# A change to a kernel

A Trainium2 kernel in raw Bass. Each change is traced through the code before it is run; then its result is given, and at the end why.

## The inputs

From the reference program:

~~~python
kernel_name = 'mk_perceiver_d2_seqx_r2_265d1f'
~~~

The reference program's inputs, by name, type and shape:

~~~text
x: float32 [16, 64, 512]
ctx_1024: float32 [16, 512, 512]
mask_1xSxS2_ff0: float32 [1, 64, 512]
mask_1x1xSxS2_fk1: float32 [1, 1, 64, 512]
L0_xattn_kernel_q: float32 [512, 512]
L0_xattn_bias_q: float32 [512]
L0_xattn_kernel_k: float32 [512, 512]
L0_xattn_bias_k: float32 [512]
L0_xattn_kernel_v: float32 [512, 512]
L0_xattn_bias_v: float32 [512]
L0_attn_conv_w: float32 [512, 4]
L0_attn_Wq: float32 [512, 256]
L0_attn_Wkg: float32 [512, 256]
L0_attn_Wv: float32 [512, 512]
L0_attn_Wg: float32 [512, 512]
L0_attn_bg: float32 [512]
L0_attn_Wout: float32 [512, 512]
L0_attn_aug_balance: float32 [256]
L0_ffn_weight: float32 [512, 512]
L0_ffn_bias: float32 [512]
L1_xattn_Wq: float32 [512, 512]
L1_xattn_bq: float32 [512]
L1_xattn_Wk: float32 [512, 512]
L1_xattn_bk: float32 [512]
L1_xattn_Wv: float32 [512, 512]
L1_xattn_bv: float32 [512]
L1_xattn_Wo: float32 [512, 512]
L1_xattn_bo: float32 [512]
L1_attn_Wq: float32 [512, 512]
L1_attn_bq: float32 [512]
L1_attn_Wk: float32 [512, 512]
L1_attn_bk: float32 [512]
L1_attn_Wv: float32 [512, 512]
L1_attn_bv: float32 [512]
L1_ffn_wi: float32 [2048, 512]
L1_ffn_bi: float32 [2048]
L1_ffn_wo: float32 [512, 2048]
L1_ffn_bo: float32 [512]
L1_ffn_lora_A: float32 [8, 16, 512]
L1_ffn_lora_B: float32 [8, 2048, 16]
L1_ffn_gate_w: float32 [8, 512]
L1_ffn_gate_b: float32 [8]
~~~

## The kernel

This version passes the check below. Parts that the changes do not touch are left out, as marked.

~~~python
from contextlib import ExitStack
import concourse.bass as bass
from concourse import mybir
F32 = mybir.dt.float32
F32R = mybir.dt.float32r
I32 = mybir.dt.int32
ALU = mybir.AluOpType
ACT = mybir.ActivationFunctionType
AX = mybir.AxisListType
P = 128
NI, NP, D = 16, 64, 512
NK = 512
C = D // P
KT = NK // P
ROWS = NI * NP
G = ROWS // P
PG = NP // G
N2 = ROWS // 512
EPS = 1e-5
GH, GDK, GDV = 16, 16, 32
GATE_NORM = 16.0
DECAY_CLAMP = 43.0
XH, XD = 16, 32
XPAIRS = XH // 2
FF, E, R = 2048, 8, 16
FT = FF // P
def after(engine, *ticks):
    for sem, value in ticks:
        engine.wait_ge(sem, value)
class Count:
    def __init__(self, sem, amount=1):
        self.sem, self.amount, self.n = sem, amount, 0
    def mark(self, ins):
        ins.then_inc(self.sem, self.amount)
        self.n += 1
        return (self.sem, self.n * self.amount)
    def now(self):
        return (self.sem, self.n * self.amount)
class Steps:
    def __init__(self, sem, per, first=0):
        self.sem, self.per, self.first = sem, per, first
    def mark(self, ins):
        ins.then_inc(self.sem, 1)
    def at(self, i, j=None):
        return (self.sem, i * self.per + self.first + (self.per if j is None else j))
def build(nc, a, out):
    ctx = ExitStack()
    names = [0]
    def sem(name):
        return ctx.enter_context(nc.semaphore(name))
    def sb(stack, name, shape, dt=F32):
        return stack.enter_context(nc.sbuf_tensor(name, shape, dt))
    pe, dve, act, pool, sp = nc.tensor, nc.vector, nc.scalar, nc.gpsimd, nc.sync
    with ctx:
        bank = ctx.enter_context(nc.psum_tensor("bank", [P, 8, 512], F32))
        X = sb(ctx, "X", [P, G, D])
        XT = sb(ctx, "XT", [P, C, ROWS])
        W = sb(ctx, "W", [P, 7, C, D])
        ident = sb(ctx, "ident", [P, P])
        vec = sb(ctx, "vec", [64, P])
        vecT = sb(ctx, "vecT", [P, 64])
        stats = sb(ctx, "stats", [P, G, 6])
        mv = sb(ctx, "mv", [P, G, 2])
        rstd = sb(ctx, "rstd", [P, G])
        half_pow = sb(ctx, "half_pow", [P, G])
        spare = {}
        def open_spare(tag):
            spare["stack"] = ExitStack()
            spare["W"] = sb(spare["stack"], f"W_{tag}", [P, 2, C, D])
        def slot(n):
            return W[:, n, :, :] if n < 7 else spare["W"][:, n - 7, :, :]
        open_spare("early")
        tpe, tdve, tact, tpool = (Count(sem(n)) for n in ("pe_done", "dve_done", "act_done", "pool_done"))
        def load(dst, src, name, engine=None):
            s = Count(sem(f"ld_{name}"), 16)
            return s.mark((engine or sp).dma_start(dst, src))
        def chain(count, engine, ins):
            t = count.mark(ins)
            after(engine, t)
            return t
        def v(ins):
            return chain(tdve, dve, ins)
        x_rows = a["x"].rearrange("i (g p) f -> g i p f", p=PG)
        x_in = [load(X[:, g, :], x_rows[g], f"x_{g}") for g in range(G)]
        def wload(n, name, dram=None, chunks=C, cols=D, lo=0):
            src = a[name] if dram is None else dram
            return load(slot(n)[:, 0:chunks, lo:lo + cols], src.rearrange("(c p) n -> p c n", p=P), f"{name}")
        s_vec = Count(sem("ld_vec"), 16)
# ... lines 89 to 97 left out
        def pcol(name, c):
            return vecT[:, col[name] + c:col[name] + c + 1]
# ... lines 100 to 109 left out
        vec_ok = tact.mark(act.copy(vecT[:, 0:nvec], bank[:, 7, 0:nvec]))
        def transpose_weights(jobs, first_bank=4, banks=4, ready=()):
            out_ticks = []
            after(pe, *ready)
            for src, dst, scale, src_ok in jobs:
                after(pe, src_ok)
                for c in range(C):
                    u = len(out_ticks)
                    b = first_bank + u % banks
                    if u >= banks:
                        after(pe, out_ticks[u - banks])
                    for o in range(C):
                        ins = pe.transpose(bank[:, b, o * P:(o + 1) * P], src[:, o, c * P:(c + 1) * P], ident[:])
                    t = tpe.mark(ins)
                    if u % 2 == 0:
                        after(act, t)
                        out_ticks.append(tact.mark(act.mul(dst[:, c, :], bank[:, b, :], scale)))
                    else:
                        after(dve, t)
                        out_ticks.append(tdve.mark(dve.tensor_scalar(dst[:, c, :], bank[:, b, :], scale, None, ALU.mult)))
            return out_ticks[-2:]
        def batch_of(T, i, n=1):
            return T.rearrange("f c (g i p) -> f c g i p", g=G, i=NI)[:, :, :, i, :]
        half_ok = tpool.mark(pool.memset(half_pow[:], -0.5))
        norm = {}
        wq_ok = []
        def row_stats(g, *ready):
            after(dve, *ready)
            v(dve.bn_stats(stats[:, g, :], X[:, g, :]))
            norm["stats"] = tdve.mark(dve.bn_aggr(mv[:, g, :], stats[:, g, :]))
        def root_of_stats():
            after(dve, norm["stats"])
            t = tdve.mark(dve.tensor_scalar(rstd[:], mv[:, :, 1], EPS, None, ALU.add))
            after(pool, t, half_ok)
            norm["root"] = tpool.mark(pool.tensor_tensor(rstd[:], rstd[:], half_pow[:], ALU.pow))
        def layer_norm(xn):
            after(dve, norm["root"])
            return [tdve.mark(dve.tensor_scalar(xn[:, g, :], X[:, g, :], mv[:, g, 0:1], rstd[:, g:g + 1],
                                                ALU.subtract, ALU.mult)) for g in range(G)]
        def layer_norm_T(order, xn, quantise=None):
            normed = layer_norm(xn)
            if quantise is not None:
                normed = quantise(xn, normed)
            turned = []
            for g in range(G):
                b = g % 4
                after(pe, normed[g])
                if g >= 4:
                    after(pe, turned[g - 4])
                for c in range(C):
                    ins = pe.transpose(bank[:, b, c * P:(c + 1) * P], xn[:, g, c * P:(c + 1) * P], ident[:])
                t = tpe.mark(ins)
                if order == "tile":
                    dst = XT[:, :, g * P:(g + 1) * P]
                    src = bank[:, b, :].rearrange("f (c r) -> f c r", c=C)
                else:
                    dst = XT[:].rearrange("f c (i p) -> f c i p", i=NI)[:, :, :, g * PG:(g + 1) * PG]
                    src = bank[:, b, :].rearrange("f (c i p) -> f c i p", c=C, i=NI)
                if g % 2:
                    after(act, t)
                    turned.append(tact.mark(act.copy(dst, src)))
                else:
                    after(dve, t)
                    turned.append(tdve.mark(dve.tensor_copy(dst, src)))
            return turned[-1], turned[-2], normed[-1]
        def project_T(w, src, m_tiles, evacuate, ready, banks=(0, 1, 2, 3)):
            after(pe, *ready)
            taken = []
# ... lines 178 to 190 left out
        def add_rows(w, src, ready, bias_ok, banks=(0, 1, 2, 3)):
            after(pe, *ready)
            taken = []
            for g in range(G):
                b = banks[g % len(banks)]
                if g >= len(banks):
                    after(pe, taken[g - len(banks)])
                for c in range(C):
                    ins = pe.matmul(bank[:, b, :], src[:, c, g * P:(g + 1) * P], w[:, c, :],
                                    start=(c == 0), stop=(c == C - 1))
                t = tpe.mark(ins)
                after(dve, t, bias_ok)
                taken.append(tdve.mark(dve.tensor_tensor(X[:, g, :], X[:, g, :], bank[:, b, :], ALU.add)))
                row_stats(g, taken[-1])
            root_of_stats()
            return taken[-1]
        def bias_rows(stack, name, ready):
            row = sb(stack, f"row_{name}", [P, D])
            t = load(row[:], a[name].rearrange("(o n) -> o n", o=1).to_broadcast([P, D]), f"row_{name}")
            after(pool, t, *ready)
            for g in range(G):
                last = tpool.mark(pool.tensor_tensor(X[:, g, :], X[:, g, :], row[:], ALU.add))
            return last
        FP6_MAX, Q_EPS = 7.5, 1e-30
        MAGIC = 1.5 * 2.0 ** 23 / 8
        def quantise(src, scratch, amax, inv, ready, last_on_pool=False):
            blocks = src.rearrange("p g (b k) -> p (g b) k", k=32)
            nb = src.shape[1] * (D // 32)
            wide = lambda ap: ap.unsqueeze(2).broadcast_to([P, nb, 32])
            flat_s = src.rearrange("p g d -> p (g d)")
            after(dve, *ready)
            v(dve.tensor_reduce(amax, blocks, AX.X, ALU.max, apply_absolute_value=True))
            v(dve.tensor_scalar(amax, amax, 1.0 / FP6_MAX, Q_EPS, ALU.mult, ALU.max))
            v(dve.reciprocal(inv, amax))
            v(dve.tensor_tensor(blocks, blocks, wide(inv), ALU.mult))
            v(dve.tensor_scalar(scratch.bitcast(I32), flat_s.bitcast(I32), 0x7F800000, None, ALU.bitwise_and))
            v(dve.tensor_scalar(scratch, scratch, 1.0, MAGIC, ALU.max, ALU.mult))
            v(dve.scalar_tensor_tensor(out=flat_s, in0=flat_s, scalar=-2.0 ** -21, in1=scratch, op0=ALU.add, op1=ALU.add))
            t = v(dve.tensor_tensor(flat_s, flat_s, scratch, ALU.subtract))
            if last_on_pool:
                after(pool, t)
                return tpool.mark(pool.tensor_tensor(blocks, blocks, wide(amax), ALU.mult))
            return v(dve.tensor_tensor(blocks, blocks, wide(amax), ALU.mult))
        def l0_cross_attention():
            ph = ExitStack()
            with ph:
# ... lines 237 to 242 left out
                cneg = sb(ph, "cneg", [P, NI // 2])
                scale = float(D) ** -0.5
                raw_s = [[sem(f"raw_{u}_{b}") for b in range(2)] for u in ("even", "odd")]
                def load_pair(j, u, step):
                    for b in range(2):
                        sp.dma_start(raw[:, u, b, :, :],
                                     a["ctx_1024"].rearrange("(j b) (k p) f -> j b p k f", b=2, p=P)[j, b]
                                     ).then_inc(raw_s[u][b], 16)
                m_in = [load(mask[h * NP:(h + 1) * NP, :], a["mask_1xSxS2_ff0"][0], f"mask0_{h}") for h in range(2)]
                load_pair(0, 0, 0)
                load_pair(1, 1, 0)
                w_raw = wload(8, "L0_ffn_weight")
                with ExitStack() as ln:
                    for g in range(G):
                        row_stats(g, x_in[g])
                    root_of_stats()
                    wkT = W[:, 3, :, :]
                    xn = q2T[:].rearrange("p c n -> p (c n)").rearrange("p (g d) -> p g d", g=G)
                    xt_ok = layer_norm_T("batch", xn)
                    wk_ok = transpose_weights([(W[:, 1, :, :], wkT, 1.0, w_k0)])
                    after(dve, vec_ok)
                    def take_q(m, n, psum, t, u):
                        dst = qT[:, m, n * 512:(n + 1) * 512]
                        after(dve, t)
                        return tdve.mark(dve.tensor_scalar(dst, psum, pcol("L0_xattn_bias_q", m), None, ALU.add))
                    q_ok = project_T(W[:, 0, :, :], XT, C, take_q, (w_q0, *xt_ok))
                    def take_q2(m, n, psum, t, u):
                        after(act, t)
                        return tact.mark(act.mul(q2T[:, m, n * 512:(n + 1) * 512], psum, -scale))
                    q2_ok = project_T(wkT, qT, C, take_q2, (*wk_ok, q_ok[-1]))
                    scratch = sb(ln, "qw_scratch", [P, 4 * D])
                    amax = sb(ln, "qw_amax", [P, 4 * D // 32])
                    inv = sb(ln, "qw_inv", [P, 4 * D // 32])
                    wq_ok.append(quantise(slot(8), scratch[:], amax[:], inv[:], (w_raw,)))
                    after(dve, *m_in)
                    v(dve.tensor_scalar(mask[:], mask[:], -1.0, None, ALU.mult))
                    for j in range(NI // 2):
                        for c in range(C):
# ... lines 281 to 325 left out
                def stage_q(j, u):
                    ring_q = pool.tensor_copy(qs[:, u, :, :], q2T[:, :, bass.ds(j * P, P)])
                    staged.mark(ring_q)
# ... lines 329 to 374 left out
                def turn_result(j, u):
                    after(pe, avc.at(j))
                    for c in range(C):
                        ins = pe.transpose(bank[:, 7, c * P:(c + 1) * P], o[:, u, c * P:(c + 1) * P], ident[:])
                    otd.mark(ins)
                    after(dve, otd.at(j))
                    for b in range(2):
                        src = bank[:, 7, :].rearrange("f (c b g p) -> f c b g p", c=C, b=2, g=G)[:, :, b, :, :]
                        otc.mark(dve.tensor_copy(batch_of(aT[:], j * 2 + b), src))
# ... lines 384 to 396 left out
        def l0_gated_attention():
            ph = ExitStack()
            with ph:
# ... lines 400 to 404 left out
                xb = sb(ph, "xb", [P, C, ROWS])
                V = sb(ph, "V", [P, G, D])
                sg = sb(ph, "sg", [P, G, D])
                cw = sb(ph, "cw", [P, C, 4])
# ... lines 409 to 415 left out
                bg_in = load(bg[:], a["L0_attn_bg"].rearrange("(o n) -> o n", o=1).to_broadcast([P, D]), "bg", act)
                p_ = lambda ins: chain(tpool, pool, ins)
                p_(pool.memset(hmask[:], 1.0))
                p_(pool.memset(half[:], -0.5))
# ... lines 420 to 425 left out
                for d in range(NI):
                    masks_ok = p_(pool.affine_select(out=cmask[:], in_=cmask[:], compare_op=ALU.not_equal, fill=1.0,
                                                     base=-PG * d, pattern=[[1, P]], channel_multiplier=-1))
                xt_ok = layer_norm_T("tile", xb[:].rearrange("p c n -> p (c n)")
                                     .rearrange("p (g d) -> p g d", g=G))
                after(dve, *xt_ok, cw_in)
                after(act, *xt_ok, cw_in)
                chunk_ok, qk_in = [], []
                for c in range(C):
                    xv = XT[:, c, :].rearrange("f (g r) -> f g r", g=G)
                    yv = xb[:, c, :].rearrange("f (g r) -> f g r", g=G)
                    v(dve.tensor_scalar(yv, xv, cw[:, c, 3:4], None, ALU.mult))
                    for lag in range(1, 4):
                        t = v(dve.scalar_tensor_tensor(out=yv[:, :, PG * lag:], in0=xv[:, :, :P - PG * lag],
                                                       scalar=cw[:, c, 3 - lag:4 - lag], in1=yv[:, :, PG * lag:],
                                                       op0=ALU.mult, op1=ALU.add))
                    after(act, t)
                    chunk_ok.append(tact.mark(act.activation(xb[:, c, :], xb[:, c, :], ACT.Silu)))
                qt = XT[:, 0:2, :]
                gt = XT[:, 2:4, :]
                after(pe, w_qk, w_kg, *xt_ok)
                for c in range(C):
                    after(pe, chunk_ok[c])
                    for u in range(8):
                        m, n = u // N2, u % N2
                        ins = pe.matmul(bank[:, u, :], W[:, 4, c, m * P:(m + 1) * P], xb[:, c, n * 512:(n + 1) * 512],
                                        start=(c == 0), stop=(c == C - 1), skip_group_check=True)
                        if c == C - 1:
# ... lines 454 to 566 left out
                def stage_group(g, u):
                    g0 = bass.ds(g, 1)
                    if not (isinstance(g, int) and g < 2):
                        after(pool, amm.at(g - 2))
                    stage.mark(pool.tensor_copy(Ks[:, u, :, :].unsqueeze(2), Kd[:, :, g0, :]))
                    stage.mark(pool.tensor_copy(qks[:, u, :, :].unsqueeze(2), qk[:, :, g0, :]))
                    for q4 in range(4):
                        stage.mark(pool.tensor_tensor(
                            Qm[:, u, 4 * q4:4 * q4 + 4, :],
                            Qd[:, q4 // 2, g0, :].broadcast_to([P, 4, P]),
                            hmask[:, 4 * (q4 % 2):4 * (q4 % 2) + 4].unsqueeze(2).broadcast_to([P, 4, P]), ALU.mult))
                def d_(g, j, ins):
                    chn.mark(ins)
                    after(dve, chn.at(g, j))
# ... lines 581 to 620 left out
                def square(g, u):
                    after(act, chn.at(g, 7))
                    sqr.mark(act.activation(sq[:], o[:, u, :], ACT.Square))
                def deviation(g, u):
                    var = mom[:, u, 1, :]
                    after(dve, sqr.at(g))
                    d_(g, 8, dve.tensor_reduce(var, heads(sq[:]), AX.X, ALU.add))
                    d_(g, 9, dve.tensor_scalar(var, var, 1.0 / GDV, EPS, ALU.mult, ALU.add))
                    after(pool, chn.at(g, 9))
                    rst.mark(pool.tensor_tensor(var, var, half[:], ALU.pow))
                def gate(g, u):
                    og = o[:, u, :]
                    ynm.mark(dve.tensor_tensor(og, og, sg[:, bass.ds(g, 1), :].rearrange("p o d -> p (o d)"), ALU.mult))
                    after(dve, ynm.at(g, 1), rst.at(g))
                    ynm.mark(dve.tensor_tensor(heads(og), heads(og), over(mom[:, u, 1, :]), ALU.mult))
                def project(g, u):
                    after(pe, ynm.at(g))
                    for c in range(C):
                        ins = pe.transpose(bank[:, 6, c * P:(c + 1) * P], o[:, u, c * P:(c + 1) * P], ident[:])
                    ytm.mark(ins)
                    after(act, ytm.at(g))
                    ytc.mark(act.copy(yT[:], bank[:, 6, :].rearrange("f (c r) -> f c r", c=C)))
                    after(pe, ytc.at(g))
                    for c in range(C):
                        ins = pe.matmul(bank[:, 7, :], yT[:, c, :], slot(7)[:, c, :], start=(c == 0), stop=(c == C - 1))
                    prj.mark(ins)
                def add(g):
                    after(dve, prj.at(g))
                    xg = X[:, bass.ds(g, 1), :].rearrange("p o d -> p (o d)")
                    xad.mark(dve.tensor_tensor(xg, xg, bank[:, 7, :], ALU.add))
# ... lines 651 to 672 left out
                group(G - 1, 1, False)
                deviation(G - 1, 1)
                add(G - 2)
                gate(G - 1, 1)
                project(G - 1, 1)
                for g in range(G - 1):
                    row_stats(g, xad.at(G - 2))
                add(G - 1)
                row_stats(G - 1, xad.at(G - 1))
                root_of_stats()
                return xad.at(G - 1)
        def l0_quantised_linear():
            ph = ExitStack()
            with ph:
                xn = sb(ph, "xn3", [P, G, D])
                wdT = sb(ph, "wdT", [P, C, D])
                scratch = sb(ph, "qscratch", [P, 2 * D])
                amax = sb(ph, "amax", [P, G // 2, 2 * D // 32])
                inv = sb(ph, "inv", [P, 2 * D // 32])
                row = sb(ph, "ffn_bias", [P, D])
                row_in = load(row[:], a["L0_ffn_bias"].rearrange("(o n) -> o n", o=1).to_broadcast([P, D]), "ffn_bias")
                for s, name in enumerate(("L1_xattn_Wq", "L1_xattn_Wk", "L1_xattn_Wv", "L1_xattn_Wo")):
                    w_x[name] = wload(s, name)
                normed = layer_norm(xn)
                wd_ok = transpose_weights([(slot(8), wdT, 1.0, wq_ok[0])], 6, 2)
                turned, added, biased = [], [], []
                def quantise_pair(j):
                    t = quantise(xn[:, 2 * j:2 * j + 2, :], scratch[:], amax[:, j, :], inv[:], (normed[2 * j + 1],),
                                 last_on_pool=True)
                    after(pe, t)
                    for g in (2 * j, 2 * j + 1):
                        after(pool, normed[g], row_in)
                        biased.append(tpool.mark(pool.tensor_tensor(X[:, g, :], X[:, g, :], row[:], ALU.add)))
                    for g in (2 * j, 2 * j + 1):
                        if g >= 2:
                            after(pe, turned[g - 2])
                        b = 4 + g % 2
                        for c in range(C):
                            ins = pe.transpose(bank[:, b, c * P:(c + 1) * P], xn[:, g, c * P:(c + 1) * P], ident[:])
                        after(act, tpe.mark(ins))
                        turned.append(tact.mark(act.copy(XT[:, :, g * P:(g + 1) * P],
                                                         bank[:, b, :].rearrange("f (c r) -> f c r", c=C))))
                def multiply_pair(j):
                    for g in (2 * j, 2 * j + 1):
                        after(pe, turned[g])
                        if g >= 4:
                            after(pe, added[g - 4])
                        for c in range(C):
                            ins = pe.matmul(bank[:, g % 4, :], XT[:, c, g * P:(g + 1) * P], wdT[:, c, :],
                                            start=(c == 0), stop=(c == C - 1))
                        product_ok.append(tpe.mark(ins))
                def add_pair(j):
                    for g in (2 * j, 2 * j + 1):
                        after(dve, product_ok[g], biased[g])
                        added.append(tdve.mark(dve.tensor_tensor(X[:, g, :], X[:, g, :], bank[:, g % 4, :], ALU.add)))
                        row_stats(g, added[-1])
                product_ok = []
                quantise_pair(0)
                after(pe, *wd_ok)
                for j in range(1, G // 2 + 2):
                    if j < G // 2:
                        quantise_pair(j)
                    if j <= G // 2:
                        multiply_pair(j - 1)
                    if j >= 2:
                        add_pair(j - 2)
                root_of_stats()
                return added[-1]
        w_x = {}
        w_5 = []
        def l1_cross_attention():
            ph = ExitStack()
            with ph:
                raw = slot(4)
                PR = W[:, 5:7, :, :].rearrange("p s c n -> p (s c) n")
                qT = W[:, 1:3, :, :].rearrange("p s c n -> p (s c n)").rearrange("p (c n) -> p c n", c=C)
# ... lines 749 to 752 left out
                QB = sb(ph, "QB", [P, 2, XPAIRS, P], F32R)
                PT = sb(ph, "PT", [P, 2, 2, KT, 2, P], F32R)
                q_low = [slot(0).rearrange("p c n -> p (c n)").rearrange("p (c n) -> p c n", c=2),
                         sb(ph, "q_low", [P, 2, ROWS])]
                mask = sb(ph, "mask4", [P, NK])
# ... lines 758 to 762 left out
                def load_context(i):
                    sp.dma_start(raw[:], a["ctx_1024"].rearrange("i (k p) f -> i p k f", p=P)[i]).then_inc(raw_s, 16)
# ... lines 765 to 780 left out
                def take_q(m, n, psum, t, u):
                    after(dve, t, w_split)
                    return tdve.mark(dve.tensor_scalar(qT[:, m, n * 512:(n + 1) * 512], psum,
                                                       pcol("L1_xattn_bq", m), -scale, ALU.add, ALU.mult))
# ... lines 785 to 794 left out
                AHEAD, USES = 12, 20
                ring = sem("c_ring")
                ring_a = sem("c_ring_a")
                ring_v = sem("c_ring_v")
                def use(i, k, fill, high, low_half, view=lambda x: x, bias=None, free=True):
                    b = bank[:, k % 4, :]
                    n = i * USES + (k + 1)
# ... lines 802 to 809 left out
                    (dve.tensor_tensor(low_half, view(b), rounded, ALU.subtract) if bias is None else
                     dve.scalar_tensor_tensor(out=low_half, in0=b, scalar=bias, in1=rounded, op0=ALU.add,
                                              op1=ALU.subtract)).then_inc(ring_v, 1)
                def out_of_ring(i, k):
                    return (ring_v, i * USES + (k + 1))
                def product(dst, stationary, moving, steps):
                    passes = [(s_, x, y) for s_ in range(steps) for x, y in ((0, 0), (0, 1), (1, 0))]
                    for n, (s_, x, y) in enumerate(passes):
                        ins = pe.matmul(dst, stationary(x, s_), moving(y, s_), start=(n == 0), stop=(n == len(passes) - 1))
                    return ins
                def context_T(i, k0, c, first=False):
                    def fill(b):
                        for k in range(KT):
                            ins = pe.transpose(b[:, k * P:(k + 1) * P], raw[:, k, c * P:(c + 1) * P], ident[:])
                        return ins
                    use(i, k0 + c, fill, ctxT[:, 0, c, :], ctxT[:, 1, c, :], free=not first)
                def keys_T(i, k0, m):
                    if m == 0:
                        after(pe, out_of_ring(i, k0 - 1))
                    use(i, k0 + m, lambda b: product(b, lambda h, c: Wkv[:, h, 0, c, m * P:(m + 1) * P],
                                                     lambda h, c: ctxT[:, h, c, :], C),
                        KTb[:, 0, m, :], KTb[:, 1, m, :], bias=pcol("L1_xattn_bk", m))
                def value_rows(i, k0, k):
                    use(i, k0 + k, lambda b: product(b, lambda h, c: ctxT[:, h, c, k * P:(k + 1) * P],
                                                     lambda h, c: Wkv[:, h, 1, c, :], C),
                        Vb[:, 0, k, :], Vb[:, 1, k, :])
# ... lines 836 to 844 left out
                def q_blocks(i):
                    n = 0
                    for q4 in range(4):
                        r = slice(32 * q4, 32 * q4 + 32)
                        block = lambda h: QB[r, h, q4 // 2::2, NP * (q4 % 2):NP * (q4 % 2) + NP]
                        for dst, src in ((block(0), qT[r, :, bass.ds(i * NP, NP)]),
                                         (block(1)[:, 0:2, :], q_low[0][r, :, bass.ds(i * NP, NP)]),
                                         (block(1)[:, 2:4, :], q_low[1][r, :, bass.ds(i * NP, NP)])):
                            if n:
                                after(pool, qblk.at(i, n))
                            qblk.mark(pool.tensor_copy(dst, src))
                            n += 1
                def softmax_tail(i, j):
                    after(dve, expd.at(i, j + 1))
                    recip.mark(dve.reciprocal(total[:, j:j + 1], total[:, j:j + 1]))
                    after(dve, recip.at(i, j + 1))
                    normed.mark(dve.tensor_scalar(PR[:, j, :], PR[:, j, :], total[:, j:j + 1], None, ALU.mult))
# ... lines 862 to 877 left out
                def probabilities_T(i, k0, j):
                    after(pe, normed.at(i, j + 1))
                    def fill(b):
                        for k in range(KT):
                            ins = pe.transpose(b[:, k * P:(k + 1) * P], PR[:, j, k * P:(k + 1) * P], ident[:])
                        return ins
                    m = j // 2
                    use(i, k0 + j, fill, PT[:, m % 2, 0, :, j % 2, :], PT[:, m % 2, 1, :, j % 2, :],
                        view=lambda b: b.rearrange("p (k r) -> p k r", k=KT))
                def attend(i, k0, m):
                    after(pe, out_of_ring(i, k0 + 2 * m + 1))
                    return product(bank[:, 6 + m // 2, (m % 2) * 256:(m % 2) * 256 + 256],
                                   lambda h, k: Vb[:, h, k, m * P:(m + 1) * P],
                                   lambda h, k: PT[:, m % 2, h, k, :, :].rearrange("p j r -> p (j r)"), KT)
# ... lines 892 to 960 left out
        def l1_linear_attention():
            ph = ExitStack()
            with ph:
# ... lines 964 to 968 left out
                V = sb(ph, "V5", [P, NI // 2, D])
# ... lines 970 to 984 left out
                after(dve, vec_ok)
                def softmax_over_positions(T, m, ready, factor, slot):
                    seg = T[:, m, :].rearrange("f (i p) -> f i p", i=NI)
                    wide = ext[:, slot, :].unsqueeze(2).broadcast_to([P, NI, NP])
# ... lines 989 to 1049 left out
                def turn_queries(j):
                    after(pe, q_sm[j])
                    for c in range(C):
                        ins = pe.transpose(bank[:, 1, c * P:(c + 1) * P], q[:, j % 2, c * P:(c + 1) * P], ident[:])
                    q_turned.append(tpe.mark(ins))
                    after(act, q_turned[j])
                    q_t[j] = tact.mark(act.copy(qT[:, j % 2, :, :], bank[:, 1, :].rearrange("f (c r) -> f c r", c=C)))
                def logits(j):
                    after(pe, q_t[j])
                    for c in range(C):
                        ins = pe.matmul(bank[:, 3, 0:P], kT[:, c, j * P:(j + 1) * P], qT[:, j % 2, c, :],
                                        start=(c == 0), stop=(c == C - 1))
                    after(dve, tpe.mark(ins))
                    at_ok[j] = v(dve.tensor_tensor(at[:], bank[:, 3, 0:P], block[:], ALU.mult))
# ... lines 1064 to 1086 left out
                after(pe, o_ok)
                added = []
                for g in range(G):
                    b = 4 + g % 4
                    if g >= 4:
                        after(pe, added[g - 4])
                    for c in range(C):
                        ins = pe.transpose(bank[:, b, c * P:(c + 1) * P], oT[:, c, g * P:(g + 1) * P], ident[:])
                    after(dve, tpe.mark(ins))
                    added.append(tdve.mark(dve.tensor_tensor(X[:, g, :], X[:, g, :], bank[:, b, :], ALU.add)))
                    row_stats(g, added[-1])
                root_of_stats()
                return added[-1]
        def l1_mixture():
            ph = ExitStack()
            with ph:
                flat_slot = lambda n: slot(n).rearrange("p c n -> p (c n)")
                hid = lambda f, n: flat_slot(f // 2)[:, (f % 2) * ROWS + n * 512:(f % 2) * ROWS + n * 512 + 512]
                lb = flat_slot(8).rearrange("p (t e r) -> p t e r", t=FT, e=E)
                raw = XT[:].rearrange("p (h c) n -> p h (c n)", h=2)
                xn = W[:, 0:2, :, :].rearrange("p s c n -> p (s c) n")
                small = slot(2)[:, 0:2, :]
                lgT = slot(3)[0:E, 0:2, :]
                zf = W[:, 4:6, :, :].rearrange("p s c n -> p s (c n)")
                picked = slot(6)
                halves = []
                def load_wi(q):
                    halves.append(load(raw[:, q % 2, :].rearrange("p (t k) -> p t k", t=4),
                                       a["L1_ffn_wi"].rearrange("(t p) k -> p t k", p=P)[:, 4 * q:4 * q + 4, :], f"wi_{q}"))
                def load_wo(w):
                    q = w % (FT // 4)
                    halves.append(load(raw[:, w % 2, :].rearrange("p (c f) -> p c f", c=C),
                                       a["L1_ffn_wo"].rearrange("(c p) f -> p c f", p=P)[:, :, 512 * q:512 * q + 512], f"wo_{w}"))
                bo = sb(ph, "bo6", [P, D])
# ... lines 1121 to 1132 left out
                BT = sb(ph, "BT", [P, 2, FF], F32R)
                AT = sb(ph, "AT", [P, 2, C, P], F32R)
# ... lines 1135 to 1139 left out
                S = sb(ph, "S6", [P, G, E])
                T = sb(ph, "T6", [P, G, E])
# ... lines 1142 to 1145 left out
                oneT = sb(ph, "oneT", [2 * E, ROWS], F32R)
# ... lines 1147 to 1152 left out
                for s in range(2):
                    p_(pool.affine_select(out=spread_f[:, s, :], in_=spread_f[:, s, :], compare_op=ALU.is_ge, fill=0.0,
                                          base=R * E * s, pattern=[[1, P]], channel_multiplier=-R))
                    t = p_(pool.affine_select(out=spread_f[:, s, :], in_=spread_f[:, s, :], compare_op=ALU.is_ge,
                                              fill=0.0, base=R - 1 - R * E * s, pattern=[[-1, P]],
                                              channel_multiplier=R))
                def split(t, high, low_half, src, *free):
                    after(act, t, *free)
                    after(dve, tact.mark(act.copy(high, src)))
                    return tdve.mark(dve.tensor_tensor(low_half, src, high.bitcast(F32), ALU.subtract))
                def product(dst, stationary, moving, steps, first=True, last=True):
                    passes = [(s_, x, y) for s_ in range(steps) for x, y in ((0, 0), (0, 1), (1, 0))]
                    for n, (s_, x, y) in enumerate(passes):
                        ins = pe.matmul(dst, stationary(x, s_), moving(y, s_), start=(first and n == 0),
                                        stop=(last and n == len(passes) - 1), skip_group_check=True)
                    return ins
                after(act, t)
                spread_ok = tact.mark(act.copy(spread[:], spread_f[:]))
                def turn_rows(g, t):
                    b = g % 4
                    after(pe, t)
                    if g >= 4:
                        after(pe, turned[g - 4])
                    for c in range(C):
                        ins = pe.transpose(bank[:, b, c * P:(c + 1) * P], xn[:, g, c * P:(c + 1) * P], ident[:])
                    cols = slice(g * P, (g + 1) * P)
                    turned.append(split(tpe.mark(ins), xT[:, 0, :, cols], xT[:, 1, :, cols],
                                        bank[:, b, :].rearrange("f (c r) -> f c r", c=C)))
# ... lines 1181 to 1221 left out
                for s, m in enumerate((m1, m2)):
# ... lines 1223 to 1228 left out
                    if s == 0:
                        v(dve.scalar_tensor_tensor(out=S[:], in0=one[:, :, 0, :], scalar=-2.0, in1=S[:],
                                                   op0=ALU.mult, op1=ALU.add))
                one_ok = t
                after(pe, lb_in)
                for q in range(FT // 4):
                    for k in range(4):
                        ins = pe.transpose(bank[:, q, k * P:(k + 1) * P], lb[:, 4 * q + k, :, :].rearrange("p e r -> p (e r)"),
                                           ident[:])
                    cols = slice(q * 512, (q + 1) * 512)
                    b_ok = split(tpe.mark(ins), BT[:, 0, cols], BT[:, 1, cols], bank[:, q, :])
                ready, used = [], []
                def turn_weight():
                    w = len(ready)
                    b = 6 + w % 2
                    after(pe, halves[w // 4], ready[w - 2] if w >= 2 else lg_read)
                    half = raw[:, (w // 4) % 2, :]
                    for k in range(4):
                        src = (half.rearrange("p (t k) -> p t k", t=4)[:, w % 4, k * P:(k + 1) * P] if w < FT else
                               half.rearrange("p (c f) -> p c f", c=C)[:, k, (w % 4) * P:(w % 4 + 1) * P])
                        ins = pe.transpose(bank[:, b, k * P:(k + 1) * P], src, ident[:])
                    t = tpe.mark(ins)
                    ready.append(split(t, wT[:, w % 2, 0, :], wT[:, w % 2, 1, :], bank[:, b, :],
                                       *([used[w - 2]] if w >= 2 else [])))
                    if w % 4 == 3 and w // 4 + 2 < 3 * FT // 4:
                        after(sp, t)
                        q = w // 4 + 2
                        load_wi(q) if q < FT // 4 else load_wo(q - FT // 4)
                turn_weight()
                after(pe, one_ok, b_ok)
                for g in range(G):
                    ins = pe.transpose(bank[0:2 * E, 2 + g // 4, (g % 4) * P:(g % 4 + 1) * P],
                                       one[:, g, :, :].rearrange("p s e -> p (s e)"), ident[:])
                after(act, tpe.mark(ins))
                t = tact.mark(act.copy(oneT[:], bank[0:2 * E, 2:4, :].rearrange("e b n -> e (b n)")))
                after(pe, t, spread_ok)
                after(dve, down_ok)
                z_ok = []
                for n in range(N2):
                    cols = slice(n * 512, (n + 1) * 512)
                    for s in range(2):
                        after(act, tpe.mark(pe.matmul(bank[:, 2 * n + s, :], spread[:, s, :], oneT[:, cols], start=True, stop=True)))
                        picked_ok = tact.mark(act.copy(picked[:, s + 2 * n, :], bank[:, 2 * n + s, :]))
                        after(dve, picked_ok)
                        t = v(dve.tensor_tensor(zf[:, s, cols], picked[:, s + 2 * n, :], bank[:, 4 + n, :], ALU.mult))
                        if s == 1:
                            t = v(dve.tensor_tensor(zf[:, 1, cols], zf[:, 1, cols], zf[:, 0, cols], ALU.subtract))
                        t = split(t, z[:, s, 0, cols], z[:, s, 1, cols], zf[:, s, cols])
                    z_ok.append(t)
                v(dve.tensor_tensor(m1[:], m1[:], m2[:], ALU.add))
                bias_s = v(dve.tensor_scalar(m2[:], m1[:], 2.0, None, ALU.mult))
                def add_bias(g):
                    after(dve, ld[2], bias_s)
                    return tdve.mark(dve.scalar_tensor_tensor(out=X[:, g, :], in0=bo[:], scalar=m2[:, g:g + 1],
                                                              in1=X[:, g, :], op0=ALU.mult, op1=ALU.add))
                relu1, relu2, joined = [], [], []
                def hidden(f, n, u):
                    b = u % 4
                    cols = slice(n * 512, (n + 1) * 512)
                    after(pe, ready[f], relu2[u - 4] if u >= 4 else picked_ok)
                    product(bank[:, b, :], lambda h, c: wT[:, f % 2, h, c * P:(c + 1) * P], lambda h, c: xT[:, h, c, cols], C,
                            last=False)
                    if u < N2:
                        after(pe, z_ok[n])
                    t = tpe.mark(product(bank[:, b, :], lambda h, _: BT[:, h, f * P:(f + 1) * P],
                                         lambda h, _: z[:, 0, h, cols], 1, first=False))
                    if n == N2 - 1:
                        used.append(t)
# ... lines 1297 to 1300 left out
                def second(f, n, u):
                    b = u % 4
                    cols = slice(n * 512, (n + 1) * 512)
                    after(pe, relu1[u])
                    t = tpe.mark(product(bank[:, b, :], lambda h, _: BT[:, h, f * P:(f + 1) * P],
                                         lambda h, _: z[:, 1, h, cols], 1, first=False))
                    after(dve, t)
                    relu2.append(v(dve.tensor_scalar(hid(f, n), bank[:, b, :], pcol("L1_ffn_bi", f), 0.0, ALU.add, ALU.max)))
                    joined.append(tdve.mark(dve.tensor_tensor(hid(f, n), hid(f, n), h1[:, u % 2, :], ALU.add)))
# ... lines 1310 to 1321 left out
                def split_hidden(w):
                    n, f = w // FT, w % FT
                    h_ready.append(split(joined[f * N2 + n], hR[:, w % 2, 0, :], hR[:, w % 2, 1, :], hid(f, n),
                                         *([produced[w - 2]] if w >= 2 else [])))
# ... lines 1326 to 1348 left out
        def store(x_ok):
            after(sp, x_ok)
            s_out = Count(sem("st_out"), 16)
            for i in range(NI):
                t = s_out.mark(sp.dma_start(out[i].rearrange("(g p) f -> p g f", p=PG), X[i * PG:(i + 1) * PG, :, :]))
            after(sp, t)
# ... lines 1355 to 1365 left out
LAST = 6
_INS = ['x', 'ctx_1024', 'mask_1xSxS2_ff0', 'mask_1x1xSxS2_fk1',
# ... lines 1368 to 1374 left out
def kernel(**inputs):
# ... lines 1376 to 1381 left out
    for name in _INS:
        arr = _np.ascontiguousarray(inputs[name])
        arrays[f"in_{name}_dram"] = arr
        aps[name] = nc.dram_tensor(f"in_{name}_dram", arr.shape, _mybir.dt.from_np(arr.dtype),
                                   kind="ExternalInput").ap()
    out = nc.dram_tensor("out_0_dram", (NI, NP, D), F32, kind="ExternalOutput").ap()
# ... lines 1388 to 1391 left out
~~~

## The check

Each version is built for the chip and then run in the instruction-level simulator with its race detector on. The run must end, and the outputs must be finite and agree with the reference within bounds. A version can fail by a data race, a semaphore race, a deadlock, NaN or inf, wrong values, a read of memory that it has not written, or a refusal by the build. The simulator fills memory that was never written with NaN and refuses most reads of bytes that still belong to an earlier tile.

## Change 1, to the kernel above

~~~diff
--- before.py
+++ after.py
@@ -62,7 +62,7 @@
         stats = sb(ctx, "stats", [P, G, 6])
         mv = sb(ctx, "mv", [P, G, 2])
         rstd = sb(ctx, "rstd", [P, G])
-        half_pow = sb(ctx, "half_pow", [P, G])
+        half_pow = sb(ctx, "half_pow", [P, 1])
         spare = {}
         def open_spare(tag):
             spare["stack"] = ExitStack()
@@ -136,16 +136,15 @@
         def row_stats(g, *ready):
             after(dve, *ready)
             v(dve.bn_stats(stats[:, g, :], X[:, g, :]))
-            norm["stats"] = tdve.mark(dve.bn_aggr(mv[:, g, :], stats[:, g, :]))
-        def root_of_stats():
-            after(dve, norm["stats"])
-            t = tdve.mark(dve.tensor_scalar(rstd[:], mv[:, :, 1], EPS, None, ALU.add))
-            after(pool, t, half_ok)
-            norm["root"] = tpool.mark(pool.tensor_tensor(rstd[:], rstd[:], half_pow[:], ALU.pow))
+            v(dve.bn_aggr(mv[:, g, :], stats[:, g, :]))
+            after(pool, tdve.mark(dve.tensor_scalar(rstd[:, g:g + 1], mv[:, g, 1:2], EPS, None, ALU.add)), half_ok)
+            norm[g] = tpool.mark(pool.tensor_tensor(rstd[:, g:g + 1], rstd[:, g:g + 1], half_pow[:], ALU.pow))
+        def normalise(xn, g):
+            after(dve, norm[g])
+            return tdve.mark(dve.tensor_scalar(xn[:, g, :], X[:, g, :], mv[:, g, 0:1], rstd[:, g:g + 1],
+                                               ALU.subtract, ALU.mult))
         def layer_norm(xn):
-            after(dve, norm["root"])
-            return [tdve.mark(dve.tensor_scalar(xn[:, g, :], X[:, g, :], mv[:, g, 0:1], rstd[:, g:g + 1],
-                                                ALU.subtract, ALU.mult)) for g in range(G)]
+            return [normalise(xn, g) for g in range(G)]
         def layer_norm_T(order, xn, quantise=None):
             normed = layer_norm(xn)
             if quantise is not None:
@@ -202,7 +201,6 @@
                 after(dve, t, bias_ok)
                 taken.append(tdve.mark(dve.tensor_tensor(X[:, g, :], X[:, g, :], bank[:, b, :], ALU.add)))
                 row_stats(g, taken[-1])
-            root_of_stats()
             return taken[-1]
         def bias_rows(stack, name, ready):
             row = sb(stack, f"row_{name}", [P, D])
@@ -255,7 +253,6 @@
                 with ExitStack() as ln:
                     for g in range(G):
                         row_stats(g, x_in[g])
-                    root_of_stats()
                     wkT = W[:, 3, :, :]
                     xn = q2T[:].rearrange("p c n -> p (c n)").rearrange("p (g d) -> p g d", g=G)
                     xt_ok = layer_norm_T("batch", xn)
@@ -434,7 +431,7 @@
                 for c in range(C):
                     xv = XT[:, c, :].rearrange("f (g r) -> f g r", g=G)
                     yv = xb[:, c, :].rearrange("f (g r) -> f g r", g=G)
-                    v(dve.tensor_scalar(yv, xv, cw[:, c, 3:4], None, ALU.mult))
+                    after(dve, tact.mark(act.activation(xb[:, c, :], XT[:, c, :], ACT.Copy, scale=cw[:, c, 3:4])))
                     for lag in range(1, 4):
                         t = v(dve.scalar_tensor_tensor(out=yv[:, :, PG * lag:], in0=xv[:, :, :P - PG * lag],
                                                        scalar=cw[:, c, 3 - lag:4 - lag], in1=yv[:, :, PG * lag:],
@@ -679,7 +676,6 @@
                     row_stats(g, xad.at(G - 2))
                 add(G - 1)
                 row_stats(G - 1, xad.at(G - 1))
-                root_of_stats()
                 return xad.at(G - 1)
         def l0_quantised_linear():
             ph = ExitStack()
@@ -693,10 +689,9 @@
                 row_in = load(row[:], a["L0_ffn_bias"].rearrange("(o n) -> o n", o=1).to_broadcast([P, D]), "ffn_bias")
                 for s, name in enumerate(("L1_xattn_Wq", "L1_xattn_Wk", "L1_xattn_Wv", "L1_xattn_Wo")):
                     w_x[name] = wload(s, name)
-                normed = layer_norm(xn)
-                wd_ok = transpose_weights([(slot(8), wdT, 1.0, wq_ok[0])], 6, 2)
-                turned, added, biased = [], [], []
+                normed, turned, added, biased = [], [], [], []
                 def quantise_pair(j):
+                    normed.extend(normalise(xn, g) for g in (2 * j, 2 * j + 1))
                     t = quantise(xn[:, 2 * j:2 * j + 2, :], scratch[:], amax[:, j, :], inv[:], (normed[2 * j + 1],),
                                  last_on_pool=True)
                     after(pe, t)
@@ -728,6 +723,7 @@
                         row_stats(g, added[-1])
                 product_ok = []
                 quantise_pair(0)
+                wd_ok = transpose_weights([(slot(8), wdT, 1.0, wq_ok[0])], 6, 2)
                 after(pe, *wd_ok)
                 for j in range(1, G // 2 + 2):
                     if j < G // 2:
@@ -736,7 +732,6 @@
                         multiply_pair(j - 1)
                     if j >= 2:
                         add_pair(j - 2)
-                root_of_stats()
                 return added[-1]
         w_x = {}
         w_5 = []
@@ -1095,7 +1090,6 @@
                     after(dve, tpe.mark(ins))
                     added.append(tdve.mark(dve.tensor_tensor(X[:, g, :], X[:, g, :], bank[:, b, :], ALU.add)))
                     row_stats(g, added[-1])
-                root_of_stats()
                 return added[-1]
         def l1_mixture():
             ph = ExitStack()
@@ -1241,7 +1235,7 @@
                 def turn_weight():
                     w = len(ready)
                     b = 6 + w % 2
-                    after(pe, halves[w // 4], ready[w - 2] if w >= 2 else lg_read)
+                    after(pe, halves[w // 4], ready[w - 2] if w >= 2 else one_turned)
                     half = raw[:, (w // 4) % 2, :]
                     for k in range(4):
                         src = (half.rearrange("p (t k) -> p t k", t=4)[:, w % 4, k * P:(k + 1) * P] if w < FT else
@@ -1254,14 +1248,13 @@
                         after(sp, t)
                         q = w // 4 + 2
                         load_wi(q) if q < FT // 4 else load_wo(q - FT // 4)
-                turn_weight()
-                after(pe, one_ok, b_ok)
+                after(pe, one_ok)
                 for g in range(G):
-                    ins = pe.transpose(bank[0:2 * E, 2 + g // 4, (g % 4) * P:(g % 4 + 1) * P],
+                    ins = pe.transpose(bank[0:2 * E, 6 + g // 4, (g % 4) * P:(g % 4 + 1) * P],
                                        one[:, g, :, :].rearrange("p s e -> p (s e)"), ident[:])
                 after(act, tpe.mark(ins))
-                t = tact.mark(act.copy(oneT[:], bank[0:2 * E, 2:4, :].rearrange("e b n -> e (b n)")))
-                after(pe, t, spread_ok)
+                one_turned = tact.mark(act.copy(oneT[:], bank[0:2 * E, 6:8, :].rearrange("e b n -> e (b n)")))
+                after(pe, one_turned, spread_ok, b_ok)
                 after(dve, down_ok)
                 z_ok = []
                 for n in range(N2):
@@ -1271,10 +1264,11 @@
                         picked_ok = tact.mark(act.copy(picked[:, s + 2 * n, :], bank[:, 2 * n + s, :]))
                         after(dve, picked_ok)
                         t = v(dve.tensor_tensor(zf[:, s, cols], picked[:, s + 2 * n, :], bank[:, 4 + n, :], ALU.mult))
-                        if s == 1:
-                            t = v(dve.tensor_tensor(zf[:, 1, cols], zf[:, 1, cols], zf[:, 0, cols], ALU.subtract))
-                        t = split(t, z[:, s, 0, cols], z[:, s, 1, cols], zf[:, s, cols])
-                    z_ok.append(t)
+                    t = v(dve.tensor_tensor(zf[:, 1, cols], zf[:, 1, cols], zf[:, 0, cols], ALU.subtract))
+                    for s in range(2):
+                        z_done = split(t, z[:, s, 0, cols], z[:, s, 1, cols], zf[:, s, cols])
+                    z_ok.append(z_done)
+                turn_weight()
                 v(dve.tensor_tensor(m1[:], m1[:], m2[:], ALU.add))
                 bias_s = v(dve.tensor_scalar(m2[:], m1[:], 2.0, None, ALU.mult))
                 def add_bias(g):
~~~

### Trace

**Step 1. The diff, hunk by hunk.**
- `half_pow` shrinks from [P, 8] to [P, 1].
- `row_stats` now also adds EPS into `rstd[:, g:g+1]` on DVE and raises it to -0.5 on Pool. `norm` is keyed by g. `root_of_stats` is gone, `normalise(xn, g)` is new, and `layer_norm` calls it for 8 values of g.
- Calls of `root_of_stats()` vanish in `add_rows`, L0 cross, gated, quantised, linear attention.
- The gated convolution's first tap moves from DVE to ACT: `act.activation(xb[:, c, :], XT[:, c, :], ACT.Copy, scale=cw[:, c, 3:4])`.
- In the quantised linear, normalisation goes into `quantise_pair`, and `transpose_weights` (banks 6, 7) moves after `quantise_pair(0)`.
- In the mixture, the one-hot transposes move from banks 2, 3 to 6, 7. The first `turn_weight` moves after the z loop and waits on `one_turned` instead of `lg_read`. The z splits come after both s trips, and `b_ok` is waited on later.

**Step 2. `row_stats`, RAW.** Does each reader see finished data? `v(dve.bn_stats(...))` and `v(dve.bn_aggr(...))` both wait for their own tick, so `mv[:, g, 1:2]` has landed. The EPS op marks tdve, Pool waits on that tick and on `half_ok`, and then `pow` marks tpool into `norm[g]`. `after(dve, norm[g])` precedes the read of `rstd[:, g:g+1]`. All operands of `pow` are [P, 1] fp32 in SBUF, legal for Pool. The memset `half_pow[:]` covers the single column.

**Step 3. `row_stats`, WAR on the next layer.** The EPS op of the next norm writes `rstd[:, g]`, which the previous `normalise` read on DVE and the previous `pow` wrote on Pool. `normalise` waited on that `pow`. The two `v` waits just ahead of the EPS op have larger tdve values than the old `normalise` mark, so that read has finished.

**Step 4. Is anything freed too early with the common root wait gone?** `normalise(xn, 0)` waits only on `norm[0]`, yet xn may lie over memory used by the previous phase. DVE's queue holds, ahead of it, `row_stats(7, ...)` with its wait on the last add into X (`xad.at(G - 1)` in gated, `taken[-1]` in `add_rows`) and its own `v` waits. DVE is strict FIFO, so those waits still stand before `normalise(0)`. Between `pow(0)` and `pow(7)` Pool has only other pows, or in the quantised phase the products and bias adds, which PE and DVE wait on through `t` and `biased[g]`. The cover is equivalent for the lines printed.

**Step 5. Pool now waits once per group. Can that close a cycle?** In `add_rows`, DVE waits on `bias_ok`, a tick passed in and so issued earlier, and Pool's pow(g) waits on DVE g. DVE waits on no later Pool op within the loop. In gated, the Pool `rst` pow of `deviation(G - 1, 1)` is issued ahead of `row_stats(0..6)`, and `gate`, which needs it, is ahead on DVE as well. No cycle there.

**Step 6. Quantised linear, trips.**
- Call 0: DVE normalises 0 and 1, then quantises with ready `normed[1]`. Pool multiplies and biases X[0], X[1] after `normed[0]`, `normed[1]`. PE waits for `t` and turns into banks 4, 5, and ACT copies to XT.
- Weights follow: u = 0..3 in banks 6, 7, 6, 7, where u = 2 waits `out_ticks[0]`. Evacuations u = 1, 3 on DVE sit behind quantise 0, which needs no PE work. `wd_ok` precedes the first product.
- j = 2: pair 2 normalises g = 4, 5 with the old `norm[4]`, `norm[5]`; `add_pair(0)` then replaces `norm[0]`, `norm[1]`. Has any group's stats been replaced before its normalise? The last pair, 3, is normalised at j = 3, while `add_pair(1)` touches 2, 3. No.
- j = 3: products g = 4, 5 wait `added[0]`, `added[1]`, appended at j = 2. j = 5 adds 6, 7.

Banks 6 and 7 were last used by `project` and `add(G - 1)`. PE now first waits on `t`, which follows `xad.at(G - 1)` through DVE, so the order is stronger than before.

**Step 7. Convolution on ACT.** ACT has `after(act, *xt_ok, cw_in)`. `xt_ok` holds `turned[7]` (ACT), `turned[6]` (DVE) and `normed[7]`. Could ACT overwrite xb while PE still reads it as xn? `turned[7]` came after PE's tick for g = 7, and matmuls complete in program order, so all transposes are over. XT is wholly written by those ticks, the ACT half by its own waited tick.
DVE then waits on the new ACT tick before lag 1 reads yv. After lag 3, ACT waits on `t` and runs Silu in place. ACT: Copy0, wait, Silu0, Copy1. DVE: wait Copy0, lags, wait Copy1. It advances.
Operand legality: ACTIVATE takes scale as a `[128,1]` pointer and computes func(scale·x + bias) in fp32, as the Trainium skill's ScalarE page says; Copy has special operand handling on its activation tables page, not detailed. A pointer scale with an immediate bias is the ordinary form. The value equals the old product with bias 0. A small doubt remains about the builder only.

**Step 8. One-hot transposes in banks 6, 7.** Who last read those banks? The logits and down-projection lines are left out, and so is the definition of `lg_read`. The old first user of bank 6 waited on `lg_read`. Now PE waits `one_ok`, the DVE tick after the top-2 masks, which are computed from the logits. The read named by `lg_read` precedes it by data dependence, if the name means what its use suggests. `down_ok` guards `bank[:, 4 + n, :]`, other banks. The printed lines show no reader of bank 7 left uncovered.

**Step 9. Reuse of banks 6, 7 and 0..3.** `one_turned` is the ACT read of `bank[0:2 * E, 6:8, :]`. `turn_weight` w = 0 (bank 6) and w = 1 (bank 7) wait on it, and w = 2 waits `ready[0]`. The name is bound before the first call. Banks 0..3: the B splits read bank q, and `b_ok` is the last one's DVE subtract, itself after the ACT copies. PE waits on it before the z matmuls at 0, 1, 2, 3. `hidden` for u < 4 still waits `picked_ok`, the last ACT read. PE's B transposes are issued before that `b_ok` wait, so no cycle.

**Step 10. z loop values.** n = 0: zf0 = picked·bank 4, zf1 = picked·bank 4, each through `v`. Then zf1 -= zf0, also waited. `split` of s = 0 and s = 1 both start from that `t`, and zf0 was not altered by the subtract. Does anything overwrite zf between? n = 1 uses other columns and bank 5. `z_ok[n]` takes the s = 1 low-half tick, later than s = 0's. Values are as before.

**Step 11. The moved `turn_weight`.** It writes `wT[:, 0]`, and `ready[0]` exists before `hidden(0, ...)`, since the z loop uses no `ready`. `halves[0]` is a DMA load waited by PE. The w % 4 == 3 reload does not fire at w = 0. `raw` over XT is read later than before; its next reload waits on PE's tick at w = 3, so it cannot come early.

**Step 12. Weighing.** No certain fault appears. The riskiest new access is the one-hot transposes into banks 6, 7, closed by `after(pe, one_ok)` on the way in and by `one_turned` on the way out; its earlier reader is unprinted. Second is the ACT Copy over xb, closed by `after(act, *xt_ok, cw_in)`. The forecast is that the version passes; if it fails, a PSUM race on bank 6 or 7 is the likeliest form.

Verdict before the run: it passes the check (chance of passing: 87 in 100).

### Result

The version passed the check.

## Why change 1 passed

A near version was refused by the build:

~~~text
AssertionError: tensor_scalar on nc.gpsimd: op0=add and op1=pow must each be one of bypass, add, subtract, mult, max, min, is_equal, is_gt, is_ge, is_le, is_lt, the Pool engine's TENSOR_SCALAR op set (neuron-cc: NCC_IXCG966 "Instruction engine check failed (Pool)"; a bit-vector op pair is a Vector-engine-only form there, NCC_IBIR766). not_equal and the bit-vector ops run on nc.vector.tensor_scalar; divide, pow, mod and abs_max on neither engine's tensor_scalar
  line 1379, in kernel: build(nc, aps, out)
  line 1351, in build: x_ok = stage()
  line 252, in l0_cross_attention: row_stats(g, x_in[g])
[cut]
~~~

From that version to this one:

~~~diff
--- before.py
+++ after.py
@@ -63,4 +63,5 @@
         mv = sb(ctx, "mv", [P, G, 2])
         rstd = sb(ctx, "rstd", [P, G])
+        half_pow = sb(ctx, "half_pow", [P, 1])
         spare = {}
         def open_spare(tag):
@@ -130,4 +131,5 @@
         def batch_of(T, i, n=1):
             return T.rearrange("f c (g i p) -> f c g i p", g=G, i=NI)[:, :, :, i, :]
+        half_ok = tpool.mark(pool.memset(half_pow[:], -0.5))
         norm = {}
         wq_ok = []
@@ -135,6 +137,7 @@
             after(dve, *ready)
             v(dve.bn_stats(stats[:, g, :], X[:, g, :]))
-            after(pool, tdve.mark(dve.bn_aggr(mv[:, g, :], stats[:, g, :])))
-            norm[g] = tpool.mark(pool.tensor_scalar(rstd[:, g:g + 1], mv[:, g, 1:2], EPS, -0.5, ALU.add, ALU.pow))
+            v(dve.bn_aggr(mv[:, g, :], stats[:, g, :]))
+            after(pool, tdve.mark(dve.tensor_scalar(rstd[:, g:g + 1], mv[:, g, 1:2], EPS, None, ALU.add)), half_ok)
+            norm[g] = tpool.mark(pool.tensor_tensor(rstd[:, g:g + 1], rstd[:, g:g + 1], half_pow[:], ALU.pow))
         def normalise(xn, g):
             after(dve, norm[g])
@@ -1233,5 +1236,5 @@
                     w = len(ready)
                     b = 6 + w % 2
-                    after(pe, halves[w // 4], ready[w - 2] if w >= 2 else t)
+                    after(pe, halves[w // 4], ready[w - 2] if w >= 2 else one_turned)
                     half = raw[:, (w // 4) % 2, :]
                     for k in range(4):
@@ -1251,6 +1254,6 @@
                                        one[:, g, :, :].rearrange("p s e -> p (s e)"), ident[:])
                 after(act, tpe.mark(ins))
-                t = tact.mark(act.copy(oneT[:], bank[0:2 * E, 6:8, :].rearrange("e b n -> e (b n)")))
-                after(pe, t, spread_ok, b_ok)
+                one_turned = tact.mark(act.copy(oneT[:], bank[0:2 * E, 6:8, :].rearrange("e b n -> e (b n)")))
+                after(pe, one_turned, spread_ok, b_ok)
                 after(dve, down_ok)
                 z_ok = []
~~~

The place that could most easily break is the per-group root in `row_stats`. This version adds EPS on DVE with `dve.tensor_scalar(..., EPS, None, ALU.add)`. It then raises to -0.5 with `pool.tensor_tensor(rstd[:, g:g + 1], rstd[:, g:g + 1], half_pow[:], ALU.pow)`, the operation the kernel already used on eight columns. `after(pool, tdve.mark(...), half_ok)` orders both inputs, and `after(dve, norm[g])` orders the reader.

The near version fused both into `pool.tensor_scalar(..., EPS, -0.5, ALU.add, ALU.pow)`. The build refused it at the first `row_stats(g, x_in[g])`: `pow` is not in Pool's TENSOR_SCALAR set. The deciding rule comes from the message, which says `pow` works on neither engine's `tensor_scalar`. This version therefore gives the exponent as a tensor to `tensor_tensor`, hence `half_pow` and its memset.

The near version also made `turn_weight` wait on `t`. That function assigns `t = tpe.mark(ins)`, so `t` is local and unbound at w = 0. The refusal came first, so this is not run; the name `one_turned` avoids it.

Elsewhere, the moved one-hot transposes are bracketed by `after(pe, one_ok)` and `one_turned`. The ACT tap follows `after(act, *xt_ok, cw_in)`, and its tick is waited on by DVE before the first lag.

On a chip. No chip run of this version is shown, and a pass in the simulator leaves that open.

The trace in hindsight. Step 2 decided the main place: its ordering is right, but "legal for Pool" was argued from shape, dtype and memory and never asked whether the instruction form admits `pow`, the point the near version failed on. Step 9 says the name "is bound before the first call" without noting that `t` would be local there. Step 8 rested on left-out lines for `lg_read` and for earlier users of banks 6 and 7; it said so. The pass settles, for this build and simulator, Step 7's doubt about Copy with a pointer scale, and shows no race reported on banks 6 and 7. Steps 6 and 11 recount correctly: pairs 0 to 3, j from 1 to 5, and a first reload at w = 3.

To carry over. When arithmetic is regrouped across engines, check each ALU op against the instruction form on that engine as well as the operands: here `pow` passes as a Pool `tensor_tensor` and is refused in a Pool `tensor_scalar`.
